# A change to a kernel

A Trainium2 kernel in raw Bass. Each change is traced through the code before it is run; then its result is given, and at the end why.

## The inputs

From the reference program:

~~~python
kernel_name = 'mk_gnn_preln_d1_gnn_r8_358d78'
_drawn_inputs = setup_inputs
def setup_inputs(seed: int=0):
    np.random.seed(seed)
    _w = jnp.asarray
    def _rec_inputs():
        import jax
        import jax.numpy as jnp
        _gk = jax.random.key(seed)
        x = -4.129e-05 + 1 * jax.random.normal(jax.random.fold_in(_gk, 1), (6250, 128), jnp.float32)
        src = jax.random.randint(jax.random.fold_in(_gk, 2), (200000,), 0, 6250, jnp.int32)
        dst = jax.random.randint(jax.random.fold_in(_gk, 3), (200000,), 0, 6250, jnp.int32)
        _o = jnp.argsort(dst, stable=True)
        src = src[_o]
        dst = dst[_o]
        edge_type_16 = jax.random.randint(jax.random.fold_in(_gk, 12), (200000,), 0, 16, jnp.int32)
        return (x, src, dst, edge_type_16)
    x, src, dst, edge_type_16 = _rec_inputs()
    def _L0_gnn_setup():
        import jax, jax.numpy as jnp
        import numpy as np
        N_NODES = 6250
        N_REL = 16
        EMB = 128
        N_BASES = 16
        N_EDGES = 125000
        key = jax.random.key(seed)
        ks = jax.random.split(key, 9)
        src = jax.random.randint(ks[0], (N_EDGES,), 0, N_NODES)
        rel = jax.random.randint(ks[1], (N_EDGES,), 0, N_REL)
        dst = jax.random.randint(ks[2], (N_EDGES,), 0, N_NODES)
        embeddings = jax.random.normal(ks[3], (N_NODES, EMB), dtype=jnp.float32)
        tokeys = jax.random.normal(ks[4], (EMB, EMB), dtype=jnp.float32) / np.sqrt(EMB)
        toqueries = jax.random.normal(ks[5], (EMB, EMB), dtype=jnp.float32) / np.sqrt(EMB)
        relations = jax.random.normal(ks[6], (N_REL, EMB), dtype=jnp.float32)
        comps = jax.random.normal(ks[7], (N_REL, N_BASES), dtype=jnp.float32) / np.sqrt(N_BASES)
        bases_w = jax.random.normal(ks[8], (N_BASES, EMB, EMB), dtype=jnp.float32) / np.sqrt(EMB)
        return {'src': src, 'rel': rel, 'dst': dst, 'embeddings': embeddings, 'tokeys': tokeys, 'toqueries': toqueries, 'relations': relations, 'comps': comps, 'bases_w': bases_w}
    _L0_gnn_all = _L0_gnn_setup()
    _L0_gnn_in = {k: v for k, v in _L0_gnn_all.items() if k in ('tokeys', 'toqueries', 'relations', 'comps', 'bases_w')}
    del _L0_gnn_all
    return {'x': x, 'src': src, 'dst': dst, 'edge_type_16': edge_type_16, 'L0_gnn_tokeys': _L0_gnn_in['tokeys'], 'L0_gnn_toqueries': _L0_gnn_in['toqueries'], 'L0_gnn_relations': _L0_gnn_in['relations'], 'L0_gnn_comps': _L0_gnn_in['comps'], 'L0_gnn_bases_w': _L0_gnn_in['bases_w']}
def setup_inputs(seed=0):
    import zlib
    import numpy as np
    out = dict(_drawn_inputs(seed))
    spreads = {}
    factors = {}
    for name, (base, spread) in spreads.items():
        noise = np.random.default_rng([zlib.crc32(name.encode()), seed]).standard_normal(out[name].shape)
        drawn = base * np.exp(spread * noise) if base else spread * noise
        out[name] = jnp.asarray(drawn.astype(out[name].dtype))
    for name, factor in factors.items():
        out[name] = (out[name] * factor).astype(out[name].dtype)
    return out
~~~

## The kernel

This version passes the check below. Parts that the changes do not touch are left out, as marked.

~~~python
from contextlib import ExitStack
import concourse.bass as bass
from concourse import mybir
from concourse.alu_op_type import AluOpType as ALU
ACT = mybir.ActivationFunctionType
AX = mybir.AxisListType
F32 = mybir.dt.float32
F16 = mybir.dt.float16
BF16 = mybir.dt.bfloat16
I32 = mybir.dt.int32
P = 128
EMB = 128
EPS = 1e-5
def program(nc, x, src, dst, rel, tokeys, toqueries, relations, comps, bases_w, out):
    N = x.shape[0]
    E = src.shape[0]
    R = relations.shape[0]
    NBASE = comps.shape[1]
    assert R == 16 and NBASE == 16 and x.shape[1] == EMB
    NB = -(-N // P)
    LASTN = N - (NB - 1) * P
    EP = 125
    NCOL = E // EP
    TC = 32
    NCH = NCOL // TC
    assert E == EP * NCOL and NCOL == NCH * TC
    WIN = 128
    G = 36
    BCAP = G * P
    STRIDE = 2 * BCAP
    FLOOR = 32
    NREC = NB * STRIDE
    BIG = 2048.0
    SENT = N << 11
    ZROWS = N * R + 1
    Z = nc.dram_tensor("Z_messages", (ZROWS, EMB), F32, kind="Internal").ap()
    stream = nc.dram_tensor("bucket_streams", (NREC // P, P), F32, kind="Internal").ap()
    with ExitStack() as ctx:
        def sb(name, shape, dt):
            return ctx.enter_context(nc.sbuf_tensor(name, shape, dt))
        def sem(name):
            return ctx.enter_context(nc.semaphore(name))
        bank = [ctx.enter_context(nc.psum_tensor(f"bank{i}", [P, 512], F32)) for i in range(8)]
        arena = sb("arena", [P, 3 * G * EMB], F32)
        Q = P // NBASE
        bases = arena[:, 0:EMB * EMB // Q].rearrange("p (h j) -> p h j", j=EMB)
        Gbuf = [arena[:, p * G * EMB:(p + 1) * G * EMB].rearrange("p (k i) -> p k i", k=G) for p in range(2)]
        OW = arena[:, 2 * G * EMB:3 * G * EMB].rearrange("p (k n) -> p k n", k=G)
# ... lines 49 to 51 left out
        ZS = [stage[:, p * 2048:(p + 1) * 2048] for p in range(2)]
        OHS = [stage[0:EP, 4096 + p * 2048:4096 + (p + 1) * 2048].bitcast(F16)
               .rearrange("p (s t) -> p s t", s=WIN) for p in range(2)]
        OHN = [stage[:, p * G * 64:(p + 1) * G * 64].bitcast(BF16).rearrange("p (k n) -> p k n", k=G) for p in range(2)]
        HALF = NB * R // 2
        GCH = -(-NB * EMB // 512)
# ... lines 58 to 68 left out
        X = sb("X", [P, NB, EMB], F32)
# ... lines 70 to 81 left out
        identf = sb("identf", [P, P], F32)
        ident4k = sb("ident4k", [P, P], F32)
        ident16 = sb("ident16", [P, P], F16)
        identb = sb("identb", [P, P], BF16)
        before16 = sb("before16", [EP, EP], F16)
        ones16 = sb("ones16", [EP, 1], F16)
        OHB = [sb(f"OHB{p}", [EP, NB, TC], F16) for p in range(2)]
        SC = [sb(f"SC{p}", [EP, NB, TC], F16) for p in range(2)]
        PFS = sb("PFS", [EP, NB, TC], F16)
        M = sb("M", [EP, NB, TC], F16)
        COUNT = [sb(f"COUNT{p}", [NB, 1], F32) for p in range(2)]
        RK16 = sb("RK16", [EP, TC], F16)
        pay_all = sb("pay_all", [P, 2, TC * 2 * NB], F16)
        PAY = [pay_all[0:EP, p, :].rearrange("p (x b t) -> p x b t", t=TC, x=2) for p in range(2)]
        OHT = pay_all[:, :, :].rearrange("p a b -> p (a b)")[:, 0:G * P].bitcast(BF16)\
            .rearrange("p (k e) -> p k e", k=G)
        DS = [sb(f"DS{p}", [P, 2 * NB], F32) for p in range(2)]
        REC = [sb(f"REC{p}", [NB, WIN], F32) for p in range(2)]
        POS = sb("POS", [NB, NCH + 1], F32)
        LIM = sb("LIM", [NB, 1], F32)
        POSI = sb("POSI", [NB, 1], I32)
        MX = sb("MX", [NB, 1], F32)
        IDXW = [sb(f"IDXW{p}", [NB, 1], I32) for p in range(2)]
        wload = sb("wload", [P, 2, EMB], F32)
        rload = sb("rload", [R, EMB + NBASE], F32)
        KQT = sb("KQT", [P, 2, EMB], F32)
# ... lines 108 to 110 left out
        QI = sb("QI", [P, 2], I32)
# ... lines 112 to 114 left out
        WT = sb("WT", [P, R, EMB], F32)
        H = sb("H", [P, EMB], F32)
        HT = [sb(f"HT{p}", [P, P], F32) for p in range(2)]
        SO = sb("SO", [P, 2 * P], F32)
        PR = [sb(f"PR{p}", [P, P], F32) for p in range(2)]
        V = sb("V", [P, NB, R], F32)
        zrow = sb("zrow", [1, EMB], F32)
        NT = sb("NT", [NB, 6], F32)
        NTI = sb("NTI", [NB, 2], I32)
        ROWI = sb("ROWI", [1, 3 * NB + 1], I32)
        upto16 = sb("upto16", [NB, NB], F32)
        PARI = sb("PARI", [NB, 2], I32)
        RL = [sb(f"RL{p}", [G, P], F32) for p in range(2)]
        RI = sb("RI", [P, G], I32)
        IDX = [sb(f"IDX{p}", [P, G], I32) for p in range(2)]
        NLI = sb("NLI", [P, 2, G], I32)
        NLF = sb("NLF", [P, G], BF16)
        INV = sb("INV", [P, G], F32)
        RRF = sb("RRF", [P, G], BF16)
        OHR = [sb(f"OHR{p}", [P, G, R], BF16) for p in range(2)]
        WC = sb("WC", [P, 6, R], F32)
        W3 = sb("W3", [P, 3, R], BF16)
        M2 = sb("M2", [P, 9, 3, R], F32)
        O = [sb(f"O{p}", [P, EMB], F32) for p in range(2)]
        small = M2[0:EP, 0:4, :, :].rearrange("p k x r -> p (k x r)")
# ... lines 140 to 145 left out
        names = """const x_in w_in bases_in edges_in kq_t kq_sb wt_mm wt_sb comps_d edge edges_done
            stat varr stdd ln ohb scan pf pfread ncount own m_sum ohs idxw mx pos pay d_mm d_sb rec_mm rec_sb scat
            h th ht so_mm so_sb prod z_mm z_sb zst0 zst1 zrow v nt nt_mm nt_row marks_sb marks_st
            rl0 rl1 rl_t ri dec nlf idx inv rrf ohn ohr cnt w w3 tp oht lk m2 we ow gat0 gat1 acc o ost0 ost1
            pool_go pe_go iota_p
            g_edges g_prep g_mask g_cnt_mm g_counted g_idx g_rows g_turn_mm g_turned g_lk g_own g_msg
            g_sum_mm g_added g_out g_stored""".split()
# ... lines 153 to 156 left out
        ost = [s["ost0"], s["ost1"]]
        def over_t(ap, n):
            return ap.unsqueeze(2).broadcast_to([ap.shape[0], ap.shape[1], n])
        def over_b(ap, n):
            return ap.unsqueeze(1).broadcast_to([ap.shape[0], n, ap.shape[1]])
        PIECES = [(48, 49, 2, 128), (0, 16, 1, 0), (16, 32, 7, 0), (32, 48, 0, 0)]
        NCOUNT = bank[2][0:NB, 192:193]
        iotaP = bank[4][:, 0:P]
        WEP = bank[4][:, P:P + G]
        TPB = (6, 7, 5, 0, 1)
        LKB = (0, 1, 5, 6)
        CNT = bank[3][:, 64:64 + R]
        def run_steps(eng, step, last):
            for i in range(4):
                step(i, i % 2)
            with eng.Fori(2, (NB - 1) // 2) as j:
                step(j * 2, 0)
                step(j * 2 + 1, 1)
            for i in range(NB - 1, last + 1):
                step(i, i % 2)
        def dyn(i):
            return not isinstance(i, int)
# ... lines 179 to 194 left out
            def store_z(i, par, n=P):
                sp.wait_ge(s["z_sb"], i * 4 + 4)
                zr = Z[bass.ds(i * (P * R), n * R), :].rearrange("(p r) i -> p (r i)", r=R)
                sp.dma_start(zr, ZS[par][0:n, :]).then_inc(zst[par], 16)
# ... lines 199 to 206 left out
                def bucket(b, par):
                    if dyn(b) or b < NB:
                        if dyn(b) or b >= 2:
                            sp.wait_ge(s["rl_t"], b - 1)
                        sp.dma_start(RL[par][:, :], stream[bass.ds(b * (STRIDE // P), G), :]).then_inc(rl[par], 16)
                    if dyn(b) or b >= 2:
                        store_out(b - 2, par)
                def store_out(b, par, n=P):
                    sp.wait_ge(s["o"], b + 1)
                    sp.dma_start(out[bass.ds(b * P, n), :], O[par][0:n, :]).then_inc(ost[par], 16)
# ... lines 217 to 237 left out
        def _(pool):
# ... lines 239 to 258 left out
            g.iota(POSI[:], [[0, 1]], base=0, channel_multiplier=STRIDE)
            g.drain().then_inc(s["const"], 1)
            pool.wait_ge(s["const"], 2)
            g.tensor_copy(POS[:, 0:1], POSI[:])
            g.memset(restart[:, :, 0:1], 0.0)
# ... lines 264 to 270 left out
            g.affine_select(out=upto16[:], in_=upto16[:], compare_op=ALU.is_ge, fill=0.0, base=0,
                            pattern=[[1, NB]], channel_multiplier=-1)
            g.drain().then_inc(s["const"], 1)
            pool.wait_ge(s["const"], 3)
            g.tensor_scalar_add(LIM[:], POS[:, 0:1], float(BCAP)).then_inc(s["const"], 1)
            def scatter(i, par):
                pool.wait_ge(s["rec_sb"], i + 1)
                pool.wait_ge(s["idxw"], i + 1)
                if dyn(i) or i >= 1:
                    pool.wait_ge(s["scat"], i * 16)
                pool.sem_inc(s["pool_go"], 1)
                g.indirect_dma_start(stream, bass.IndirectOffsetOnAxis(IDXW[par][:, 0:1], 1), REC[par][:], None)\
                    .then_inc(s["scat"], 16)
            def key_query(i, par):
                pool.wait_ge(s["so_sb"], i + 1)
                if dyn(i) or i >= 2:
                    pool.wait_ge(s["rec_mm"], i - 1)
                g.tensor_tensor(PR[par][:], SO[:, 0:P], SO[:, P:2 * P], ALU.mult).then_inc(s["prod"], 1)
            def step(i, par):
                if dyn(i) or 1 <= i <= NB:
                    key_query(i - 1, 1 - par)
                if dyn(i) or 2 <= i:
                    scatter(i - 2, par)
# ... lines 294 to 313 left out
                    def tile(k):
                        g.indirect_dma_start(Gbuf[par][:, k, :], None, Z, bass.IndirectOffsetOnAxis(IDX[par][:, k:k + 1], 0))\
                            .then_inc(gat[par], 16)
                    def tail(k):
                        with pool.If(n > k):
                            tile(k)
                            if k + 1 < G:
                                tail(k + 1)
# ... lines 322 to 340 left out
        def _(dve):
            v = nc.vector
            cnt = {}
            def chain(ins, name):
                cnt[name] = cnt.get(name, 0) + 1
                ins.then_inc(s[name], 1)
                dve.wait_ge(s[name], cnt[name])
            dve.wait_ge(s["edges_in"], 48)
            SRC, DST, REL, A, B = raw
# ... lines 350 to 383 left out
            def bucket_onehot(i, par):
                if dyn(i) or i >= 2:
                    dve.wait_ge(s["m_sum"], i - 1)
                v.tensor_tensor(OHB[par][:], iotaB[:], over_b(q16[:, bass.ds(i * TC, TC)], NB), ALU.is_equal)\
                    .then_inc(s["ohb"], 1)
                dve.wait_ge(s["ohb"], i + 1)
                if dyn(i) or i >= 2:
                    dve.wait_ge(s["pf"], i * 4 - 4)
                v.tensor_tensor_scan(SC[par][:].rearrange("p b t -> p (b t)"),
                                     restart[:].rearrange("p b t -> p (b t)"),
                                     OHB[par][:].rearrange("p b t -> p (b t)"), 0.0, ALU.mult, ALU.add)\
                    .then_inc(s["scan"], 1)
            def payload(i, par):
                if dyn(i) or i >= 2:
                    dve.wait_ge(s["d_mm"], i - 1)
                for k, half in enumerate((hi16, lo16)):
                    v.tensor_tensor(PAY[par][:, k, :, :], OHB[par][:], over_b(half[:, bass.ds(i * TC, TC)], NB), ALU.mult)\
                        .then_inc(s["pay"], 1)
            def chunk_counts(i, par):
                dve.wait_ge(s["ncount"], i + 1)
                if dyn(i) or i >= 1:
                    dve.wait_ge(s["mx"], i)
                    dve.wait_ge(s["pos"], i)
                v.tensor_tensor(MX[:], COUNT[par][:], MX[:], ALU.max).then_inc(s["mx"], 1)
                v.scalar_tensor_tensor(out=POS[:, bass.ds(i + 1, 1)], in0=COUNT[par][:], scalar=POS[:, bass.ds(i, 1)],
                                       in1=LIM[:], op0=ALU.add, op1=ALU.min).then_inc(s["pos"], 1)
# ... lines 410 to 423 left out
            def normalise(i):
                if dyn(i) or i >= 1:
                    dve.wait_ge(s["th"], i)
                v.tensor_scalar(H[:], X[:, bass.ds(i, 1), :].rearrange("p a i -> p (a i)"), mv[:, bass.ds(i, 1), 0],
                                rstd[:, bass.ds(i, 1)], ALU.subtract, ALU.mult).then_inc(s["h"], 1)
            def window_index(i, par):
                if dyn(i) or i >= 2:
                    dve.wait_ge(s["scat"], i * 16 - 16)
                v.tensor_copy(IDXW[par][:], POS[:, bass.ds(i, 1)]).then_inc(s["idxw"], 1)
            def step(i, par):
                if dyn(i) or 2 <= i:
                    window_index(i - 2, par)
                if dyn(i) or i < NB:
                    normalise(i)
                if dyn(i) or i < NCH:
                    chunk_counts(i, par)
                if dyn(i) or i + 1 < NCH:
                    bucket_onehot(i + 1, 1 - par)
                if dyn(i) or i < NCH:
                    payload(i, par)
                if dyn(i) or i < NCH:
                    ranks(i, par)
# ... lines 446 to 450 left out
            v.tensor_copy(IDXW[NCH % 2][:], POS[:, NCH:NCH + 1]).then_inc(s["idxw"], 1)
            dve.wait_ge(s["mx"], NCH)
            chain(v.tensor_tensor(NT[:, 0:1], POS[:, NCH:NCH + 1], POS[:, 0:1], ALU.subtract), "nt")
            chain(v.tensor_scalar(NTI[:, 0:1], NT[:, 0:1], float(P - 1), None, ALU.add), "nt")
# ... lines 455 to 464 left out
            dve.wait_ge(s["nt_row"], 1)
            bad = dve.value_load(ROWI[0:1, 3 * NB:3 * NB + 1], min_val=0, max_val=16 * NB)
            with dve.If(bad < 1):
                def tables(b, par):
                    dve.wait_ge(s["rl_t"], b + 1)
                    if dyn(b) or b >= 1:
                        dve.wait_ge(s["dec"], b * 2)
                        dve.wait_ge(s["idx"], b)
                    v.tensor_copy(RI[:], bank[3][:, 0:G]).then_inc(s["ri"], 1)
                    dve.wait_ge(s["ri"], b + 1)
                    if dyn(b) or b >= 1:
                        dve.wait_ge(s["rrf"], b)
                    v.tensor_scalar(NLI[:, 0, :], RI[:], 127, None, ALU.bitwise_and).then_inc(s["dec"], 1)
                    v.tensor_scalar(NLI[:, 1, :], RI[:], 7, R - 1, ALU.logical_shift_right, ALU.bitwise_and)\
                        .then_inc(s["dec"], 1)
                    v.tensor_scalar(INV[:], RI[:], float(SENT), float(R), ALU.is_ge, ALU.mult).then_inc(s["inv"], 1)
                    dve.wait_ge(s["dec"], b * 2 + 2)
                    dve.wait_ge(s["inv"], b + 1)
                    if dyn(b) or b >= 1:
                        dve.wait_ge(s["ohn"], b)
                        dve.wait_ge(s["ohr"], b)
                    v.tensor_copy(NLF[:], NLI[:, 0, :]).then_inc(s["nlf"], 1)
                    v.tensor_tensor(RRF[:], NLI[:, 1, :], INV[:], ALU.add).then_inc(s["rrf"], 1)
                    dve.wait_ge(s["nlf"], b + 1)
                    dve.wait_ge(s["rrf"], b + 1)
                    if dyn(b) or b >= 2:
                        dve.wait_ge(s["ow"], b - 1)
                    v.tensor_tensor(OHR[par][:], over_b(iotaP[:, 0:R], G), over_t(RRF[:], R), ALU.is_equal)\
                        .then_inc(s["ohr"], 1)
                    v.tensor_tensor(OHN[par], over_b(iotaP, G), over_t(NLF[:], P), ALU.is_equal)\
                        .then_inc(s["ohn"], 1)
                def gather_index(b, par):
                    if dyn(b) or b >= 2:
                        dve.wait_ge(s["acc"], b - 1)
                    v.tensor_scalar(IDX[par][:], RI[:], 7, None, ALU.logical_shift_right).then_inc(s["idx"], 1)
                def weights(b, par):
                    dve.wait_ge(s["cnt"], b + 1)
                    vb = V[:, bass.ds(b, 1), :].rearrange("p a r -> p (a r)")
                    base = 7 * b
                    def link(ins, k):
                        ins.then_inc(s["w"], 1)
                        dve.wait_ge(s["w"], base + k)
                    link(v.tensor_scalar(WC[:, 0, :], CNT, 1.0, None, ALU.max), 1)
                    link(v.tensor_tensor(WC[:, 1, :], WC[:, 0, :], vb, ALU.mult), 2)
                    link(v.reciprocal(WC[:, 2, :], WC[:, 1, :]), 3)
                    link(v.tensor_tensor(WC[:, 3, :], WC[:, 2, :], vb, ALU.mult), 4)
                    if dyn(b) or b >= 1:
                        dve.wait_ge(s["lk"], b)
                    link(v.tensor_copy(W3[:, 0, :], WC[:, 3, :]), 5)
                    link(v.tensor_tensor(WC[:, 4, :], WC[:, 3, :], W3[:, 0, :], ALU.subtract), 6)
                    link(v.tensor_copy(W3[:, 1, :], WC[:, 4, :]), 7)
                    v.tensor_tensor(W3[:, 2, :], WC[:, 4, :], W3[:, 1, :], ALU.subtract).then_inc(s["w3"], 1)
                def edge_weights(b, par):
                    dve.wait_ge(s["lk"], b + 1)
                    for k in range(4):
                        if dyn(b) or b >= 1 or k >= 1:
                            dve.wait_ge(s["we"], b * 4 + k)
                        lk = bank[LKB[k]][:, 0:9 * 3 * R].rearrange("p (k x r) -> p k x r", x=3, r=R)
                        oh = OHR[par][:, 9 * k:9 * k + 9, :].unsqueeze(2).broadcast_to([P, 9, 3, R])
                        v.tensor_tensor(M2[:], lk, oh, ALU.mult).then_inc(s["m2"], 1)
                        dve.wait_ge(s["m2"], b * 4 + k + 1)
                        v.tensor_reduce(WEP[:, 9 * k:9 * k + 9], M2[:].rearrange("p k x r -> p k (x r)"), AX.X, ALU.add)\
                            .then_inc(s["we"], 1)
                def weighted_onehot(b, par):
                    dve.wait_ge(s["we"], b * 4 + 4)
                    if dyn(b) or b >= 1:
                        dve.wait_ge(s["acc"], b)
                    v.tensor_tensor(OW, OHN[par], over_t(WEP, P), ALU.mult).then_inc(s["ow"], 1)
                def finish(b, par):
                    dve.wait_ge(s["acc"], b + 1)
                    if dyn(b) or b >= 2:
                        dve.wait_ge(ost[par], out_total(b))
                    v.scalar_tensor_tensor(out=O[par][:], in0=bank[2][:, 0:EMB], scalar=0.0,
                                           in1=X[:, bass.ds(b, 1), :].rearrange("p a i -> p (a i)"), op0=ALU.max, op1=ALU.add)\
                        .then_inc(s["o"], 1)
                def stepb(b, par, o_total):
                    stored["o"] = o_total
                    if dyn(b) or b + 1 < NB:
                        tables(b + 1, 1 - par)
                    if dyn(b) or b < NB:
                        weights(b, par)
                    if dyn(b) or 1 <= b:
                        finish(b - 1, 1 - par)
                    if dyn(b) or b + 1 < NB:
                        gather_index(b + 1, 1 - par)
                    if dyn(b) or b < NB:
                        edge_weights(b, par)
                        weighted_onehot(b, par)
                stored = {}
                out_total = lambda b: stored["o"]
                for p in range(2):
                    dve.wait_ge(zst[p], 16 * ((NB + 1 - p) // 2))
                v.tensor_copy(iotaP, iotaN[:]).then_inc(s["iota_p"], 1)
                dve.wait_ge(s["iota_p"], 1)
                tables(0, 0)
                gather_index(0, 0)
                for b in range(2):
# ... lines 562 to 579 left out
                def masks(t, base):
                    v.tensor_scalar(gen_node, iotaN[0:EP, :], gen_nloc[:, bass.ds(t, 1)], None, ALU.is_equal)\
                        .then_inc(s["g_mask"], 1)
                    v.tensor_tensor(gen_bucket, iotaB[:, :, 0], q16[:, bass.ds(t, 1)].broadcast_to([EP, NB]), ALU.is_equal)\
                        .then_inc(s["g_mask"], 1)
                    v.tensor_scalar(gen_r, iotaN[0:EP, 0:R], gen_rel[:, bass.ds(t, 1)], None, ALU.is_equal)\
                        .then_inc(s["g_mask"], 1)
                    dve.wait_ge(s["g_mask"], base + 3)
                    v.tensor_tensor(gen_br, over_t(gen_bucket, R), over_b(gen_r, NB), ALU.mult).then_inc(s["g_mask"], 1)
                    dve.wait_ge(s["g_mask"], base + 4)
# ... lines 590 to 625 left out
        def _(act):
# ... lines 627 to 636 left out
            def relu_ht(i, par):
                act.wait_ge(s["th"], i + 1)
                if dyn(i) or i >= 2:
                    act.wait_ge(s["z_mm"], i * 4 - 4)
                a.activation(HT[par][:], bank[6][:, 0:P], ACT.Relu).then_inc(s["ht"], 1)
            def copy_prefix(i, par):
                for k, (b0, b1, pb, c0) in enumerate(PIECES):
                    act.wait_ge(s["pf"], i * 4 + k + 1)
                    if k == 0:
                        if dyn(i) or i >= 2:
                            act.wait_ge(s["mx"], i - 1)
                            act.wait_ge(s["pos"], i - 1)
                        a.copy(COUNT[par][:], NCOUNT).then_inc(s["ncount"], 1)
                        if dyn(i) or i >= 1:
                            act.wait_ge(s["own"], i)
                    a.copy(PFS[:, b0:b1, :].rearrange("p b t -> p (b t)"), bank[pb][0:EP, c0:c0 + (b1 - b0) * TC])\
                        .then_inc(s["pfread"], 1)
            def copy_so(i):
                act.wait_ge(s["so_mm"], i + 1)
                if dyn(i) or i >= 1:
                    act.wait_ge(s["prod"], i)
                a.copy(SO[:], bank[6][:, 0:2 * P]).then_inc(s["so_sb"], 1)
            def copy_d(i, par):
                act.wait_ge(s["d_mm"], i + 1)
                if dyn(i) or i >= 2:
                    act.wait_ge(s["rec_mm"], i - 1)
                a.copy(DS[par][:], bank[2][:, 0:2 * NB]).then_inc(s["d_sb"], 1)
            def copy_rec(i, par):
                act.wait_ge(s["rec_mm"], i + 1)
                if dyn(i) or i >= 2:
                    act.wait_ge(s["scat"], i * 16 - 16)
                a.activation(REC[par][:], bank[3][0:NB, 0:WIN], ACT.Copy, bias=BIG * 4097).then_inc(s["rec_sb"], 1)
                if dyn(i) or i < NB:
                    a.activation(V[:, bass.ds(i, 1), :].rearrange("p a r -> p (a r)"), bank[3][:, 256:256 + R],
                                 ACT.Exp, scale=1.0 / EMB).then_inc(s["v"], 1)
                else:
                    a.copy(stats[0:1, 0, 0:1], stats[0:1, 0, 1:2]).then_inc(s["v"], 1)
            def copy_z(i, par):
                for k in range(4):
                    act.wait_ge(s["z_mm"], i * 4 + k + 1)
                    if k == 0 and (dyn(i) or i >= 2):
                        act.wait_ge(zst[par], z_total(i))
                    a.copy(ZS[par][:, k * 512:(k + 1) * 512], bank[4 + k % 2][:, :]).then_inc(s["z_sb"], 1)
            tot = {}
            z_total = lambda i: tot["z"]
            def step(i, par, zt):
                tot["z"] = zt
                if dyn(i) or i < NCH:
                    copy_prefix(i, par)
                if dyn(i) or i < NB:
                    relu_ht(i, par)
                if dyn(i) or 1 <= i <= NCH:
                    copy_d(i - 1, 1 - par)
                if dyn(i) or i < NB:
                    copy_so(i)
                    copy_z(i, par)
                if dyn(i) or 2 <= i:
                    copy_rec(i - 2, par)
# ... lines 695 to 699 left out
            for i in range(NB - 1, NCH + 2):
                step(i, i % 2, (i // 2) * 16)
            act.wait_ge(s["nt_row"], 1)
            bad = act.value_load(ROWI[0:1, 3 * NB:3 * NB + 1], min_val=0, max_val=16 * NB)
            with act.If(bad < 1):
                def bucket(b, par):
                    act.wait_ge(s["tp"], b + 1)
                    if dyn(b) or b >= 1:
                        act.wait_ge(s["lk"], b)
                    for k in range(5):
                        n = min(8, G - 8 * k)
                        a.copy(OHT[:, 8 * k:8 * k + n, :].rearrange("p k e -> p (k e)"),
                               bank[TPB[k]][:, :].bitcast(BF16)[:, 0:n * P]).then_inc(s["oht"], 1)
                bucket(0, 0)
                bucket(1, 1)
                with act.Fori(1, (NB - 1) // 2) as j:
                    bucket(j * 2, 0)
                    bucket(j * 2 + 1, 1)
                bucket(NB - 1, 0)
            with act.If(bad > 0):
                with act.Fori(0, NCOL) as t:
                    act.wait_ge(s["g_turn_mm"], t + 1)
                    a.copy(gen_nodeT, bank[6][:, 0:EP]).then_inc(s["g_turned"], 1)
        @block.tensor
        def _(pe):
# ... lines 725 to 727 left out
            t_.transpose(bank[4][:, 0:P], wload[:, 0, :], identf[:])
            t_.transpose(bank[4][:, P:2 * P], wload[:, 1, :], identf[:]).then_inc(s["kq_t"], 1)
            t_.transpose(bank[5][:, 0:R], rload[:, 0:EMB], identf[0:R, 0:R])
            t_.transpose(bank[5][0:NBASE, 64:64 + R], rload[:, EMB:EMB + NBASE], identf[0:R, 0:R])\
# ... lines 732 to 757 left out
            def transpose_h(i):
                pe.wait_ge(s["h"], i + 1)
                if dyn(i) or i >= 1:
                    pe.wait_ge(s["so_sb"], i)
                t_.transpose(bank[6][:, 0:P], H[:], identf[:]).then_inc(s["th"], 1)
# ... lines 763 to 775 left out
            def keys_queries(i, par):
                pe.wait_ge(s["ht"], i + 1)
                t_.matmul(bank[6][:, 0:P], KQT[:, 0, :], HT[par][:], start=True, stop=True)
                t_.matmul(bank[6][:, P:2 * P], KQT[:, 1, :], HT[par][:], start=True, stop=True)\
                    .then_inc(s["so_mm"], 1)
            def messages(i, par):
                for k in range(4):
                    if dyn(i) or i >= 1 or k >= 2:
                        pe.wait_ge(s["z_sb"], i * 4 + k - 1)
                    t_.matmul(bank[4 + k % 2][:, :], HT[par][:], WT[:, 4 * k:4 * k + 4, :].rearrange("p r i -> p (r i)"),
                              start=True, stop=True).then_inc(s["z_mm"], 1)
            def records(i, par):
                pe.wait_ge(s["d_sb"], i + 1)
                if dyn(i) or i >= 1:
                    pe.wait_ge(s["rec_sb"], i)
                    pe.wait_ge(s["v"], i)
                if dyn(i) or i < NB:
                    pe.wait_ge(s["prod"], i + 1)
                    t_.matmul(bank[3][:, 256:256 + R], PR[par][:], relT[:], start=True, stop=True)
                t_.matmul(bank[3][0:NB, 0:WIN], DS[par][:, 0:NB], ident4k[:], start=True, stop=False)
                t_.matmul(bank[3][0:NB, 0:WIN], DS[par][:, NB:2 * NB], identf[:], start=False, stop=True)\
                    .then_inc(s["rec_mm"], 1)
            def step(i, par):
                if dyn(i) or i < NCH:
                    prefix(i, par)
                if dyn(i) or i < NB:
                    transpose_h(i)
                if dyn(i) or 1 <= i <= NCH:
                    compact(i - 1, 1 - par)
                if dyn(i) or i < NB:
                    keys_queries(i, par)
                    messages(i, par)
                if dyn(i) or 2 <= i:
                    records(i - 2, par)
            run_steps(pe, step, NCH + 1)
            pe.wait_ge(s["rec_sb"], NCH)
            pe.wait_ge(s["v"], NCH)
            pe.wait_ge(s["nt"], 10)
            t_.matmul(bank[3][0:1, 0:NB], NT[:, 1:2], identf[0:NB, 0:NB], start=True, stop=True)
# ... lines 815 to 820 left out
            with pe.If(bad < 1):
                def turn_records(b, par, rl_total):
                    pe.wait_ge(rl[par], rl_total)
                    if dyn(b) or b >= 1:
                        pe.wait_ge(s["ri"], b)
                    if dyn(b) or b >= 2:
                        pe.wait_ge(s["w"], b * 7 - 7)
                    pe.sem_inc(s["pe_go"], 1)
                    t_.transpose(bank[3][:, 0:G], RL[par][:], identf[0:G, 0:G]).then_inc(s["rl_t"], 1)
                def tables(b, par):
                    pe.wait_ge(s["ohn"], b + 1)
                    pe.wait_ge(s["ohr"], b + 1)
                    if dyn(b) or b + 1 < NB:
                        pe.wait_ge(s["ri"], b + 2)
                    for k in range(G):
                        mm = t_.matmul(CNT, OHN[par][:, k, :], OHR[par][:, k, :], start=(k == 0), stop=(k == G - 1))
                    mm.then_inc(s["cnt"], 1)
                    if dyn(b) or b >= 1:
                        pe.wait_ge(s["m2"], b * 4)
                        pe.wait_ge(s["oht"], b * 5)
                    for k in range(G):
                        mm = t_.transpose(bank[TPB[k // 8]][:, :].bitcast(BF16)[:, k % 8 * P:(k % 8 + 1) * P],
                                          OHN[par][:, k, :], identb[:])
                    mm.then_inc(s["tp"], 1)
                def lookups(b):
                    pe.wait_ge(s["oht"], b * 5 + 5)
                    pe.wait_ge(s["w3"], b + 1)
                    for k in range(G):
                        m = k % 9
                        mm = t_.matmul(bank[LKB[k // 9]][:, m * 3 * R:(m + 1) * 3 * R], OHT[:, k, :],
                                       W3[:].rearrange("p x r -> p (x r)"), start=(m == 0), stop=True,
                                       skip_group_check=True)
                    mm.then_inc(s["lk"], 1)
                def aggregate(b, par):
                    g_total = pe.value_load(ROWI[0:1, bass.ds(b + (1 + par) * NB, 1)], min_val=16 * FLOOR, max_val=16 * G * (NB + 1) // 2)
                    pe.wait_ge(s["ow"], b + 1)
                    pe.wait_ge(gat[par], g_total)
                    if dyn(b) or b >= 1:
                        pe.wait_ge(s["o"], b)
                    for k in range(G):
                        mm = t_.matmul(bank[2][:, 0:EMB], OW[:, k, :], Gbuf[par][:, k, :],
                                       start=(k == 0), stop=(k == G - 1))
                    mm.then_inc(s["acc"], 1)
                def stepb(b, par, rl_total):
                    if dyn(b) or b + 1 < NB:
                        turn_records(b + 1, 1 - par, rl_total)
                    if dyn(b) or b < NB:
                        tables(b, par)
                    if dyn(b) or b >= 1:
                        aggregate(b - 1, 1 - par)
                    if dyn(b) or b < NB:
                        lookups(b)
# ... lines 873 to 903 left out
_INS = ["x", "src", "dst", "edge_type_16", "L0_gnn_tokeys", "L0_gnn_toqueries", "L0_gnn_relations",
        "L0_gnn_comps", "L0_gnn_bases_w"]
def kernel(**inputs):
# ... lines 907 to 912 left out
    for name in _INS:
        a = _np.ascontiguousarray(inputs[name])
        arrays[f"in_{name}"] = a
        args.append(nc.dram_tensor(f"in_{name}", a.shape, _mybir.dt.from_np(a.dtype), kind="ExternalInput").ap())
    o = nc.dram_tensor("out_0", inputs["x"].shape, _mybir.dt.float32, kind="ExternalOutput").ap()
# ... lines 918 to 921 left out
~~~

## The check

Each version is built for the chip and then run in the instruction-level simulator with its race detector on. The run must end, and the outputs must be finite and agree with the reference within bounds. A version can fail by a data race, a semaphore race, a deadlock, NaN or inf, wrong values, a read of memory that it has not written, or a refusal by the build. The simulator fills memory that was never written with NaN and refuses most reads of bytes that still belong to an earlier tile.

## Change 1, to the kernel above

~~~diff
--- before.py
+++ after.py
@@ -93,8 +93,10 @@
         RK16 = sb("RK16", [EP, TC], F16)
         pay_all = sb("pay_all", [P, 2, TC * 2 * NB], F16)
         PAY = [pay_all[0:EP, p, :].rearrange("p (x b t) -> p x b t", t=TC, x=2) for p in range(2)]
-        OHT = pay_all[:, :, :].rearrange("p a b -> p (a b)")[:, 0:G * P].bitcast(BF16)\
-            .rearrange("p (k e) -> p k e", k=G)
+        late = pay_all[:, :, :].rearrange("p a b -> p (a b)")
+        ORT = late[:, 0:G // 2 * P].bitcast(BF16).rearrange("p (k e) -> p k e", e=P)
+        BD = late[:, G // 2 * P:G // 2 * P + 2 * P].bitcast(BF16).rearrange("p (t n) -> p t n", t=2)
+        own8 = late[:, G // 2 * P + 2 * P:G // 2 * P + 2 * P + 16 * P].bitcast(F32).rearrange("p (t n) -> p t n", t=8)
         DS = [sb(f"DS{p}", [P, 2 * NB], F32) for p in range(2)]
         REC = [sb(f"REC{p}", [NB, WIN], F32) for p in range(2)]
         POS = sb("POS", [NB, NCH + 1], F32)
@@ -132,8 +134,14 @@
         INV = sb("INV", [P, G], F32)
         RRF = sb("RRF", [P, G], BF16)
         OHR = [sb(f"OHR{p}", [P, G, R], BF16) for p in range(2)]
-        WC = sb("WC", [P, 6, R], F32)
-        W3 = sb("W3", [P, 3, R], BF16)
+        WC = sb("WC", [P, 6, P], F32)
+        W3 = sb("W3", [P, 2, P], BF16)
+        CX = sb("CX", [P, P], F32)
+        VR = sb("VR", [P, 8, R], F32)
+        ORD = sb("ORD", [P, G, 4, R], BF16)
+        RS = sb("RS", [P, 8, R], F32)
+        T8 = sb("T8", [P, 8], F32)
+        X3 = sb("X3", [P, 3], F32)
         M2 = sb("M2", [P, 9, 3, R], F32)
         O = [sb(f"O{p}", [P, EMB], F32) for p in range(2)]
         small = M2[0:EP, 0:4, :, :].rearrange("p k x r -> p (k x r)")
@@ -146,7 +154,7 @@
         names = """const x_in w_in bases_in edges_in kq_t kq_sb wt_mm wt_sb comps_d edge edges_done
             stat varr stdd ln ohb scan pf pfread ncount own m_sum ohs idxw mx pos pay d_mm d_sb rec_mm rec_sb scat
             h th ht so_mm so_sb prod z_mm z_sb zst0 zst1 zrow v nt nt_mm nt_row marks_sb marks_st
-            rl0 rl1 rl_t ri dec nlf idx inv rrf ohn ohr cnt w w3 tp oht lk m2 we ow gat0 gat1 acc o ost0 ost1
+            rl0 rl1 rl_t ri dec nlf idx inv rrf ohn ohr ord vr cnt cm cx cs masks x3 w w3 bd tp oht lk ow gat0 gat1 acc o ost0 ost1
             pool_go pe_go iota_p
             g_edges g_prep g_mask g_cnt_mm g_counted g_idx g_rows g_turn_mm g_turned g_lk g_own g_msg
             g_sum_mm g_added g_out g_stored""".split()
@@ -162,10 +170,10 @@
         PIECES = [(48, 49, 2, 128), (0, 16, 1, 0), (16, 32, 7, 0), (32, 48, 0, 0)]
         NCOUNT = bank[2][0:NB, 192:193]
         iotaP = bank[4][:, 0:P]
-        WEP = bank[4][:, P:P + G]
-        TPB = (6, 7, 5, 0, 1)
-        LKB = (0, 1, 5, 6)
-        CNT = bank[3][:, 64:64 + R]
+        CNT = bank[3][:, 64:64 + P]
+        VT = bank[3][:, 64 + P:64 + 2 * P]
+        TPB = (5, 6, 7)
+        LKB = ((0, 1), (6, 7))
         def run_steps(eng, step, last):
             for i in range(4):
                 step(i, i % 2)
@@ -273,6 +281,18 @@
             g.drain().then_inc(s["const"], 1)
             pool.wait_ge(s["const"], 3)
             g.tensor_scalar_add(LIM[:], POS[:, 0:1], float(BCAP)).then_inc(s["const"], 1)
+            g.memset(RS[:], 0.0)
+            g.memset(T8[:], 1.0)
+            g.drain().then_inc(s["masks"], 1)
+            pool.wait_ge(s["masks"], 1)
+            for k in range(8):
+                g.affine_select(out=RS[:], in_=RS[:], compare_op=ALU.not_equal, fill=1.0, base=-R * k,
+                                pattern=[[0, 8], [-1, R]], channel_multiplier=1)
+            g.affine_select(out=T8[:], in_=T8[:], compare_op=ALU.is_ge, fill=0.0, base=0,
+                            pattern=[[-R, 8]], channel_multiplier=1)
+            g.affine_select(out=T8[:], in_=T8[:], compare_op=ALU.is_ge, fill=0.0, base=R - 1,
+                            pattern=[[R, 8]], channel_multiplier=-1)
+            g.drain().then_inc(s["masks"], 1)
             def scatter(i, par):
                 pool.wait_ge(s["rec_sb"], i + 1)
                 pool.wait_ge(s["idxw"], i + 1)
@@ -465,12 +485,13 @@
             dve.wait_ge(s["nt_row"], 1)
             bad = dve.value_load(ROWI[0:1, 3 * NB:3 * NB + 1], min_val=0, max_val=16 * NB)
             with dve.If(bad < 1):
-                def tables(b, par):
+                def records(b):
                     dve.wait_ge(s["rl_t"], b + 1)
                     if dyn(b) or b >= 1:
                         dve.wait_ge(s["dec"], b * 2)
                         dve.wait_ge(s["idx"], b)
                     v.tensor_copy(RI[:], bank[3][:, 0:G]).then_inc(s["ri"], 1)
+                def tables(b, par):
                     dve.wait_ge(s["ri"], b + 1)
                     if dyn(b) or b >= 1:
                         dve.wait_ge(s["rrf"], b)
@@ -488,7 +509,8 @@
                     dve.wait_ge(s["nlf"], b + 1)
                     dve.wait_ge(s["rrf"], b + 1)
                     if dyn(b) or b >= 2:
-                        dve.wait_ge(s["ow"], b - 1)
+                        dve.wait_ge(s["ow"], b * 9 - 9)
+                        dve.wait_ge(s["ord"], b - 1)
                     v.tensor_tensor(OHR[par][:], over_b(iotaP[:, 0:R], G), over_t(RRF[:], R), ALU.is_equal)\
                         .then_inc(s["ohr"], 1)
                     v.tensor_tensor(OHN[par], over_b(iotaP, G), over_t(NLF[:], P), ALU.is_equal)\
@@ -497,39 +519,51 @@
                     if dyn(b) or b >= 2:
                         dve.wait_ge(s["acc"], b - 1)
                     v.tensor_scalar(IDX[par][:], RI[:], 7, None, ALU.logical_shift_right).then_inc(s["idx"], 1)
+                def own_counts(b):
+                    dve.wait_ge(s["cnt"], b + 1)
+                    if dyn(b) or b >= 1:
+                        dve.wait_ge(s["cx"], b)
+                    for h in range(2):
+                        v.tensor_tensor(own8[:, 4 * h:4 * h + 4, :], bank[h][:, :].rearrange("p (t n) -> p t n", t=4),
+                                        over_t(T8[:, 4 * h:4 * h + 4], P), ALU.mult).then_inc(s["cm"], 1)
+                    dve.wait_ge(s["cm"], b * 2 + 2)
+                    if dyn(b) or b >= 1:
+                        dve.wait_ge(s["cs"], b)
+                    v.tensor_copy(VR[:], V[:, bass.ds(b, 1), :].broadcast_to([P, 8, R])).then_inc(s["vr"], 1)
+                    v.tensor_reduce(CX[:], own8.rearrange("p t n -> p n t"), AX.X, ALU.add).then_inc(s["cx"], 1)
                 def weights(b, par):
-                    dve.wait_ge(s["cnt"], b + 1)
-                    vb = V[:, bass.ds(b, 1), :].rearrange("p a r -> p (a r)")
-                    base = 7 * b
+                    dve.wait_ge(s["cs"], b + 1)
+                    base = 10 * b
                     def link(ins, k):
                         ins.then_inc(s["w"], 1)
                         dve.wait_ge(s["w"], base + k)
                     link(v.tensor_scalar(WC[:, 0, :], CNT, 1.0, None, ALU.max), 1)
-                    link(v.tensor_tensor(WC[:, 1, :], WC[:, 0, :], vb, ALU.mult), 2)
+                    link(v.tensor_tensor(WC[:, 1, :], VT, WC[:, 0, :], ALU.mult), 2)
                     link(v.reciprocal(WC[:, 2, :], WC[:, 1, :]), 3)
-                    link(v.tensor_tensor(WC[:, 3, :], WC[:, 2, :], vb, ALU.mult), 4)
-                    if dyn(b) or b >= 1:
-                        dve.wait_ge(s["lk"], b)
+                    link(v.tensor_tensor(WC[:, 3, :], VT, WC[:, 2, :], ALU.mult), 4)
                     link(v.tensor_copy(W3[:, 0, :], WC[:, 3, :]), 5)
                     link(v.tensor_tensor(WC[:, 4, :], WC[:, 3, :], W3[:, 0, :], ALU.subtract), 6)
                     link(v.tensor_copy(W3[:, 1, :], WC[:, 4, :]), 7)
-                    v.tensor_tensor(W3[:, 2, :], WC[:, 4, :], W3[:, 1, :], ALU.subtract).then_inc(s["w3"], 1)
-                def edge_weights(b, par):
-                    dve.wait_ge(s["lk"], b + 1)
-                    for k in range(4):
-                        if dyn(b) or b >= 1 or k >= 1:
-                            dve.wait_ge(s["we"], b * 4 + k)
-                        lk = bank[LKB[k]][:, 0:9 * 3 * R].rearrange("p (k x r) -> p k x r", x=3, r=R)
-                        oh = OHR[par][:, 9 * k:9 * k + 9, :].unsqueeze(2).broadcast_to([P, 9, 3, R])
-                        v.tensor_tensor(M2[:], lk, oh, ALU.mult).then_inc(s["m2"], 1)
-                        dve.wait_ge(s["m2"], b * 4 + k + 1)
-                        v.tensor_reduce(WEP[:, 9 * k:9 * k + 9], M2[:].rearrange("p k x r -> p k (x r)"), AX.X, ALU.add)\
-                            .then_inc(s["we"], 1)
+                    link(v.tensor_tensor(WC[:, 5, :], WC[:, 4, :], W3[:, 1, :], ALU.subtract), 8)
+                    link(v.tensor_scalar(WC[:, 0, :], WC[:, 5, :], X3[:, 2:3], None, ALU.mult), 9)
+                    link(v.scalar_tensor_tensor(out=WC[:, 1, :], in0=W3[:, 1, :], scalar=X3[:, 1:2], in1=WC[:, 0, :],
+                                                op0=ALU.mult, op1=ALU.add), 10)
+                    if dyn(b) or b >= 1:
+                        dve.wait_ge(s["lk"], b * 5)
+                    for h in range(2):
+                        half = slice(64 * h, 64 * h + 64)
+                        v.scalar_tensor_tensor(out=BD[half, h, :], in0=W3[half, 0, :], scalar=X3[half, 0:1],
+                                               in1=WC[half, 1, :], op0=ALU.mult, op1=ALU.add).then_inc(s["bd"], 1)
                 def weighted_onehot(b, par):
-                    dve.wait_ge(s["we"], b * 4 + 4)
                     if dyn(b) or b >= 1:
                         dve.wait_ge(s["acc"], b)
-                    v.tensor_tensor(OW, OHN[par], over_t(WEP, P), ALU.mult).then_inc(s["ow"], 1)
+                    for k in range(5):
+                        dve.wait_ge(s["lk"], b * 5 + k + 1)
+                        for h in range(2 if k < 4 else 1):
+                            n = 8 * k + 4 * h
+                            v.tensor_tensor(OW[:, n:n + 4, :], OHN[par][:, n:n + 4, :],
+                                            bank[LKB[k % 2][h]][:, :].rearrange("p (t n) -> p t n", t=4), ALU.mult)\
+                                .then_inc(s["ow"], 1)
                 def finish(b, par):
                     dve.wait_ge(s["acc"], b + 1)
                     if dyn(b) or b >= 2:
@@ -540,22 +574,28 @@
                 def stepb(b, par, o_total):
                     stored["o"] = o_total
                     if dyn(b) or b + 1 < NB:
+                        records(b + 1)
+                    if dyn(b) or b < NB:
+                        own_counts(b)
+                        weights(b, par)
+                    if dyn(b) or b + 1 < NB:
                         tables(b + 1, 1 - par)
-                    if dyn(b) or b < NB:
-                        weights(b, par)
                     if dyn(b) or 1 <= b:
                         finish(b - 1, 1 - par)
                     if dyn(b) or b + 1 < NB:
                         gather_index(b + 1, 1 - par)
                     if dyn(b) or b < NB:
-                        edge_weights(b, par)
                         weighted_onehot(b, par)
                 stored = {}
                 out_total = lambda b: stored["o"]
                 for p in range(2):
                     dve.wait_ge(zst[p], 16 * ((NB + 1 - p) // 2))
                 v.tensor_copy(iotaP, iotaN[:]).then_inc(s["iota_p"], 1)
-                dve.wait_ge(s["iota_p"], 1)
+                v.memset(BD[:], 0.0).then_inc(s["iota_p"], 1)
+                dve.wait_ge(s["masks"], 2)
+                v.tensor_tensor(X3[:], T8[:, 0:3], T8[:, 4:7], ALU.add).then_inc(s["iota_p"], 1)
+                dve.wait_ge(s["iota_p"], 3)
+                records(0)
                 tables(0, 0)
                 gather_index(0, 0)
                 for b in range(2):
@@ -702,14 +742,22 @@
             act.wait_ge(s["nt_row"], 1)
             bad = act.value_load(ROWI[0:1, 3 * NB:3 * NB + 1], min_val=0, max_val=16 * NB)
             with act.If(bad < 1):
+                def spread_relations(b, par):
+                    act.wait_ge(s["ohr"], b + 1)
+                    if dyn(b) or b >= 1:
+                        act.wait_ge(s["tp"], b)
+                    a.copy(ORD[:], OHR[par][:].unsqueeze(2).broadcast_to([P, G, 4, R])).then_inc(s["ord"], 1)
                 def bucket(b, par):
                     act.wait_ge(s["tp"], b + 1)
                     if dyn(b) or b >= 1:
-                        act.wait_ge(s["lk"], b)
-                    for k in range(5):
-                        n = min(8, G - 8 * k)
-                        a.copy(OHT[:, 8 * k:8 * k + n, :].rearrange("p k e -> p (k e)"),
+                        act.wait_ge(s["lk"], b * 5)
+                    for k in range(3):
+                        n = min(8, G // 2 - 8 * k)
+                        a.copy(ORT[:, 8 * k:8 * k + n, :].rearrange("p k e -> p (k e)"),
                                bank[TPB[k]][:, :].bitcast(BF16)[:, 0:n * P]).then_inc(s["oht"], 1)
+                    if dyn(b) or b + 1 < NB:
+                        spread_relations(b + 1, 1 - par)
+                spread_relations(0, 0)
                 bucket(0, 0)
                 bucket(1, 1)
                 with act.Fori(1, (NB - 1) // 2) as j:
@@ -824,36 +872,50 @@
                     if dyn(b) or b >= 1:
                         pe.wait_ge(s["ri"], b)
                     if dyn(b) or b >= 2:
-                        pe.wait_ge(s["w"], b * 7 - 7)
+                        pe.wait_ge(s["w"], b * 10 - 10)
                     pe.sem_inc(s["pe_go"], 1)
                     t_.transpose(bank[3][:, 0:G], RL[par][:], identf[0:G, 0:G]).then_inc(s["rl_t"], 1)
                 def tables(b, par):
                     pe.wait_ge(s["ohn"], b + 1)
                     pe.wait_ge(s["ohr"], b + 1)
+                    if dyn(b) or b >= 1:
+                        pe.wait_ge(s["ow"], b * 9)
+                    for k in range(9):
+                        n = min(8, G - k // 2 * 8)
+                        mm = t_.matmul(bank[k % 2][0:n * R, :],
+                                       OHR[par][:, k // 2 * 8:k // 2 * 8 + n, :].rearrange("p k r -> p (k r)"),
+                                       OHN[par][:, 4 * k:4 * k + 4, :].rearrange("p k n -> p (k n)"),
+                                       start=(k < 2), stop=True, skip_group_check=True)
+                    mm.then_inc(s["cnt"], 1)
+                    if dyn(b) or b >= 1:
+                        pe.wait_ge(s["oht"], b * 3)
+                    pe.wait_ge(s["ord"], b + 1)
+                    for k in range(G // 2):
+                        mm = t_.transpose(bank[TPB[k // 8]][:, :].bitcast(BF16)[:, k % 8 * P:(k % 8 + 1) * P],
+                                          ORD[:, 2 * k:2 * k + 2, :, :].rearrange("p k x r -> p (k x r)"), identb[:])
+                    mm.then_inc(s["tp"], 1)
+                def sum_counts(b):
+                    pe.wait_ge(s["v"], NCH)
+                    pe.wait_ge(s["cx"], b + 1)
                     if dyn(b) or b + 1 < NB:
                         pe.wait_ge(s["ri"], b + 2)
-                    for k in range(G):
-                        mm = t_.matmul(CNT, OHN[par][:, k, :], OHR[par][:, k, :], start=(k == 0), stop=(k == G - 1))
-                    mm.then_inc(s["cnt"], 1)
-                    if dyn(b) or b >= 1:
-                        pe.wait_ge(s["m2"], b * 4)
-                        pe.wait_ge(s["oht"], b * 5)
-                    for k in range(G):
-                        mm = t_.transpose(bank[TPB[k // 8]][:, :].bitcast(BF16)[:, k % 8 * P:(k % 8 + 1) * P],
-                                          OHN[par][:, k, :], identb[:])
-                    mm.then_inc(s["tp"], 1)
+                    pe.wait_ge(s["vr"], b + 1)
+                    t_.matmul(VT, VR[:].rearrange("p t r -> p (t r)"), identf[:], start=True, stop=True)
+                    t_.matmul(CNT, RS[:].rearrange("p t r -> p (t r)"), CX[:], start=True, stop=True).then_inc(s["cs"], 1)
                 def lookups(b):
-                    pe.wait_ge(s["oht"], b * 5 + 5)
-                    pe.wait_ge(s["w3"], b + 1)
-                    for k in range(G):
-                        m = k % 9
-                        mm = t_.matmul(bank[LKB[k // 9]][:, m * 3 * R:(m + 1) * 3 * R], OHT[:, k, :],
-                                       W3[:].rearrange("p x r -> p (x r)"), start=(m == 0), stop=True,
-                                       skip_group_check=True)
-                    mm.then_inc(s["lk"], 1)
+                    pe.wait_ge(s["oht"], b * 3 + 3)
+                    pe.wait_ge(s["bd"], b * 2 + 2)
+                    for k in range(5):
+                        if k >= 2:
+                            pe.wait_ge(s["ow"], b * 9 + 2 * k - 2)
+                        for m in range(4 if k < 4 else 2):
+                            mm = t_.matmul(bank[LKB[k % 2][m // 2]][:, m % 2 * 2 * P:(m % 2 + 1) * 2 * P], ORT[:, 4 * k + m, :],
+                                           BD[:].rearrange("p t n -> p (t n)"), start=(m % 2 == 0), stop=True,
+                                           skip_group_check=True)
+                        mm.then_inc(s["lk"], 1)
                 def aggregate(b, par):
                     g_total = pe.value_load(ROWI[0:1, bass.ds(b + (1 + par) * NB, 1)], min_val=16 * FLOOR, max_val=16 * G * (NB + 1) // 2)
-                    pe.wait_ge(s["ow"], b + 1)
+                    pe.wait_ge(s["ow"], b * 9 + 9)
                     pe.wait_ge(gat[par], g_total)
                     if dyn(b) or b >= 1:
                         pe.wait_ge(s["o"], b)
@@ -866,6 +928,7 @@
                         turn_records(b + 1, 1 - par, rl_total)
                     if dyn(b) or b < NB:
                         tables(b, par)
+                        sum_counts(b)
                     if dyn(b) or b >= 1:
                         aggregate(b - 1, 1 - par)
                     if dyn(b) or b < NB:
~~~

### Trace

1. The hunks, in order.
 - `pay_all` is recut into `ORT`, `BD` and `own8`.
 - `WC` and `W3` grow; `CX, VR, ORD, RS, T8, X3` are new.
 - Semaphores `ord vr cm cx cs masks x3 bd` come in; `m2 we` go.
 - `CNT` and `VT` sit in bank 3, `TPB` is 5, 6, 7, and `LKB` is (0,1),(6,7).
 - Pool builds `RS` and `T8`.
 - DVE splits `records` from `tables`, adds `own_counts`, and rewrites `weights` and `weighted_onehot`.
 - `stepb` is reordered, and the start adds the `BD` memset and `X3`.
 - ACT adds `spread_relations` and copies 3 pieces instead of 5.
 - PE counts in banks 0 and 1, transposes `ORD`, adds `sum_counts`, and runs lookups in 5 rounds.

2. Space. `pay_all` holds 2*32*2*49 = 6272 F16 per partition. `ORT` takes 2304, `BD` 256, `own8` 2048, so 4608 fit, and `own8` starts at byte 5120, which is 4-byte aligned. New SBUF is about 2688+416+512+512+4608+512+44 = 9292 bytes. The printed tensors with plausible hidden ones stay below 208 KiB, but the total cannot be formed.

3. Masks. `T8` keeps p-16t >= 0 and 15+16t-p >= 0, so it is 1 where p//16 == t. `RS` gets 1 where p-16k-r == 0, so where p%16 == r. `X3[:,j]` is 1 for p//16 in {j, j+4}. The values are right.

4. Are the in-place selects on Pool ordered? `g.memset(RS[:], 0.0)` is followed by a drain and `pool.wait_ge(s["masks"], 1)`. The eight selects on `RS` and the two on `T8` then follow with no wait between them. Each reads the partitions it writes. The Trainium skill's GPSIMD page says core k serves partitions 16k..16k+15 of every instruction and starts N+1 when its share of N is finished; staleness arises where a different core wrote. Here partitions match elementwise, so every core reads only its own work. The final drain gives `masks` 2, and DVE waits for it. On that statement the chain holds, though the surrounding code drains even between same-partition pairs such as `POSI` to `POS`. This remains the riskiest place.

5. Counts. k=0 uses OHR groups 0..7 (128 columns) against OHN groups 0..3 (512 columns) into bank 0; k=1 uses the same OHR against groups 4..7 into bank 1. k=8 uses groups 32..35, n=4, and writes rows 0:64 of bank 0. `start=(k < 2)` clears each bank once over 128 partitions, so the rest accumulate. The diagonal blocks are rows 16t with column block t, picked by `T8[:, 4h:4h+4]`. `CX[(t,r), n]` then sums one block, and `RS` repeats the total over all t. `VT` is V transposed by `identf`. Both write bank 3, at columns 64..191 and 192..319. The second start clears bits, not data.

6. Could NaN from V's last 22 rows spread through `identf`? Those rows come from X's block 48 through normalise. The line that fills them is not printed, but X of all 128 partitions is already read in normalise, and unwritten bytes would be refused there.

7. Weights. Links 1 to 10 wait on each other, with base 10b. Each `tensor_tensor` has at most one PSUM operand (`VT` or `bank[h]`). `BD[half,h,:]` gets high, middle and low parts at x=0, 1, 2 and zero at x=3; off-diagonal blocks stay zero from the memset. `ORD` columns (g,x,r) transpose into matching rows, so round k, piece m gives edge groups 8k+2m and 8k+2m+1. Half h of `weighted_onehot` reads groups 8k+4h to 8k+4h+3, two m per bank: the indices agree. Start at m%2==0 clears the bank; the other matmul finds clear bits at disjoint columns and overwrites.

8. Bank reuse.
 - The `ow` totals after rounds are 2, 4, 6, 8, 9. Round 2 waits for 9b+2, round 3 for 9b+4, round 4 for 9b+6; each matches the last read of its banks.
 - Round 0 on banks 0 and 1 waits for `bd` 2b+2, after `cm`.
 - Round 1 on banks 6 and 7 is behind `oht` 3b+3.
 - PE `tables(b)` waits for `ow` 9b before banks 0, 1, 6, 7, and for `oht` 3b before bank 5.
 - In bank 3, `turn_records(b+1)` waits for `w` 10b, so links 1, 2 and 4 of b-1 are past; for b+1=1 nothing precedes. `sum_counts(b)` waits for `ri` b+2, so the RI read is over; at b=48 no records are pending.

9. The removed blocks carried `m2`, `we` and `w3` waits.
 - `W3` and `WC` are rewritten at b+1 before any new `lk` wait. Were the previous `bd` instructions complete? `weighted_onehot(b)` waited for `lk`, behind PE's wait for `bd` 2b+2, so they were.
 - `OHR[par]` reuse waits for `ord` b-1 and `ow` 9b-9, and `cnt` was waited for in `own_counts`.
 - `ORD` is rewritten after `tp` b.
 - `VR` and `CX` are rewritten after `cs` b, `own8` after `cx` b.
 - `RI` is rewritten after `dec` 2b and `idx` b.

10. Progress, b=0: DVE has done tables(0). PE turns record 1, counts, needs `ord` 1 (ACT's spread_relations(0,0), needing `ohr` 1), and transposes. DVE records(1) gives `ri` 2, then `cm`, `vr`, `cx`; PE gives `cs`; DVE gives `bd` 2. ACT gives `oht` 3, and lookups run. Middle, b=10: tables(10) waits for `ow` 90, from weighted_onehot(9), which needs `acc` 9 from aggregate(8), placed before lookups(9). ACT's spread(11) needs `ohr` 12, which DVE's tables(11) gives after weights(10) without any `oht` of 10. finish(9) waits for `acc` 10, and PE aggregates 9 after sum_counts(10), which DVE has already served. Last, b=48: spread is skipped, `ri` is not required, and aggregate(48) waits for `ow` 441 = 9*49. No cycle appears.

11. Start. `BD` overlays PAY; DVE is past `nt_row`, behind PE's record chain and so behind compact's reads. `iota_p` gets 3 increments from DVE and a wait for 3, so `iotaP`, `BD` and `X3` are settled. The ACT broadcast copy has three free dimensions. BF16 transposes go into a BF16 view, in even runs. `V` is ordered by PE's `v` NCH wait and by `nt_row` for DVE.

12. Weighing. No wrong index, count or bank was found. The riskiest new access is the in-place `affine_select` run on `RS` and `T8`, closed by the per-core partition split and the final `g.drain().then_inc(s["masks"], 1)`. If it were not accepted, a data race would come first. The forecast is a pass.

Verdict before the run: it passes the check (chance of passing: 66 in 100).

### Result

The version failed with a data race.

~~~text
RaceCondition: Single-core race (core 0)
READ(RS) without proper synchronization with prior op WRITE(RS) which is Pool instruction #37, but this READ is only synchronized with Pool instructions through #36.
Prior Instruction I-237 :  PL TensorScalarAffineSelect out=[dt.float32@RS_set:[[128, 128], [1, 128]]] in=[R[Pool_val_1065353216_238], dt.float32@RS_set:[[128, 128], [1, 128]]] base=0 pattern=[[0, 8], [-1, 16]] channel_multiplier=1 compare_op=AluOpType.not_equal fill_value=nan 
Current Instruction I-240 :  PL TensorScalarAffineSelect out=[dt.float32@RS_set:[[128, 128], [1, 128]]] in=[R[Pool_val_1065353216_241], dt.float32@RS_set:[[128, 128], [1, 128]]] base=-16 pattern=[[0, 8], [-1, 16]] channel_multiplier=1 compare_op=AluOpType.not_equal fill_value=nan 
~~~

## Trying a fix

Step 4 found this place and wrongly closed it. The message's WRITE(RS) is Pool instruction #37, I-237, the k=0 select with base=0; the unsynchronized reader, covered only through #36, is I-240, the k=1 select with base=-16. Each in-place select needs a completion wait, as does the `T8` pair.

~~~diff
--- before.py
+++ after.py
@@ -289,6 +289,10 @@
                 g.affine_select(out=RS[:], in_=RS[:], compare_op=ALU.not_equal, fill=1.0, base=-R * k,
                                 pattern=[[0, 8], [-1, R]], channel_multiplier=1)
+                g.drain().then_inc(s["masks"], 1)
+                pool.wait_ge(s["masks"], k + 2)
             g.affine_select(out=T8[:], in_=T8[:], compare_op=ALU.is_ge, fill=0.0, base=0,
                             pattern=[[-R, 8]], channel_multiplier=1)
+            g.drain().then_inc(s["masks"], 1)
+            pool.wait_ge(s["masks"], 10)
             g.affine_select(out=T8[:], in_=T8[:], compare_op=ALU.is_ge, fill=0.0, base=R - 1,
                             pattern=[[R, 8]], channel_multiplier=-1)
@@ -593,5 +597,5 @@
                 v.tensor_copy(iotaP, iotaN[:]).then_inc(s["iota_p"], 1)
                 v.memset(BD[:], 0.0).then_inc(s["iota_p"], 1)
-                dve.wait_ge(s["masks"], 2)
+                dve.wait_ge(s["masks"], 11)
                 v.tensor_tensor(X3[:], T8[:, 0:3], T8[:, 4:7], ALU.add).then_inc(s["iota_p"], 1)
                 dve.wait_ge(s["iota_p"], 3)
~~~

The `masks` count is 1 after the memsets, 2 to 9 after the eight `RS` selects, 10 after the first `T8` select and 11 after the second. Pool waits for each value before the next dependent select, and DVE waits for 11 before reading `T8`; PE reaches `RS` behind DVE's `cx`. No space is added and no wait precedes its increment. The main risk is a later fault in the new bucket pipeline that this early stop hid, though its printed counts agree. Chance of passing: 72 in 100.

The patched version passed the check.

The run confirms that the ten selects, each with its own drain and a Pool wait before the next, pass the check; the patched version was not run on a chip. The patch cures the fault and keeps the change whole. It gives up the overlap between neighbouring selects, including one that the data does not need: the wait for 9 orders the last `RS` select before the first `T8` select, which touch different buffers. No run tested the `T8` hunk alone.

## Why change 1 failed

The deciding rule comes from the race detector's message: queue position on Pool does not order a read after the previous write; a wait on a completion count or an explicit drain between the two does. Before the change these selects did not exist, and the printed select on `upto16` is followed by a drain and `pool.wait_ge(s["const"], 3)`.

For a chip the outcome is unclear (not run). All selects start at partition 0, so each core rereads its own 16 partitions. The Trainium skill's "GPSIMD Engine Reference" describes stale reads of what a different core wrote, and counts a write as complete when it has landed, not when it is pushed.

The trace in hindsight. Step 4 went wrong, and step 12 leaned on it. It stood on the exact pair, "The eight selects on `RS` and the two on `T8` then follow with no wait between them", then closed the question because the partitions match elementwise. It assumed that a warning about different cores implies an order within one core, and that the checker grants one. The printed code pointed the other way, as the step itself noted: `g.iota(POSI[:], ...)` is followed by `g.drain().then_inc(s["const"], 1)` and `pool.wait_ge(s["const"], 2)` before `g.tensor_copy(POS[:, 0:1], POSI[:])`, although both start at partition 0. The final drain in step 12 closes nothing between the selects.

The in-place pair on `T8` is the same slip; the patched version puts a wait inside both runs. The space sum of 9292 bytes, the `ow` totals and the mask patterns recount correctly.

To carry over. When a change adds a Pool instruction that reads what an earlier Pool instruction wrote, in place or not, look between the two for a semaphore wait that counts the write's completion or an explicit drain, even when both cover the same partitions; a drain before or after the run orders nothing inside it.
